# A change to a kernel

A Trainium2 kernel in raw Bass. Each change is traced through the code before it is run; then its result is given, and at the end why.

## The inputs

The reference program's inputs, by name, type and shape:

~~~text
x: float32 [32, 56, 256]
ctx_512: float32 [32, 1500, 64]
L0_attn_ln_w: float32 [256]
L0_attn_ln_b: float32 [256]
L0_attn_in_proj_W: float32 [96, 256]
L0_attn_conv_w: float32 [96, 1, 3]
L0_attn_conv_b: float32 [96]
L0_attn_x_proj_W: float32 [38, 96]
L0_attn_dt_proj_W: float32 [96, 6]
L0_attn_dt_proj_b: float32 [96]
L0_attn_A_log: float32 [96, 16]
L0_attn_D_param: float32 [96]
L0_attn_out_proj_W: float32 [256, 96]
L0_xattn_Wq: float32 [2048, 256]
L0_xattn_w_kc_q: float32 [16, 128, 192]
L0_xattn_w_kc_kv: float32 [16, 128, 64]
L0_xattn_W_qr: float32 [16, 192, 64]
L0_xattn_W_kr: float32 [16, 64, 64]
L0_xattn_Wo: float32 [256, 2048]
L0_ffn_gate_w: float32 [704, 256]
L0_ffn_up_w: float32 [704, 256]
L0_ffn_down_w: float32 [256, 704]
L0_ffn_gate_s: float32 [704]
L0_ffn_up_s: float32 [704]
L0_ffn_down_s: float32 [256]
L1_attn_Wq1: float32 [256, 256]
L1_attn_Wq2: float32 [256, 256]
L1_attn_Wk: float32 [256, 256]
L1_attn_Wv: float32 [256, 256]
L1_attn_Wlam: float32 [256, 16]
L1_attn_Wo: float32 [256, 256]
L1_xattn_Wq: float32 [256, 256]
L1_xattn_Wkv_expand: float32 [512, 64]
L1_xattn_Wout: float32 [256, 256]
L1_ffn_router_w: float32 [256, 32]
L1_ffn_router_bias: float32 [32]
L1_ffn_w_gate: float32 [32, 256, 128]
L1_ffn_w_up: float32 [32, 256, 128]
L1_ffn_w_down: float32 [32, 128, 256]
L1_ffn_sw_gate: float32 [256, 256]
L1_ffn_sw_up: float32 [256, 256]
L1_ffn_sw_down: float32 [256, 256]
~~~

## The kernel

This version passes the check below. Parts that the changes do not touch are left out, as marked.

~~~python
import numpy as np
import concourse.bass as bass
from concourse import mybir
from concourse.alu_op_type import AluOpType as ALU
F32 = mybir.dt.float32
F32R = mybir.dt.float32r
BF16 = mybir.dt.bfloat16
ACT = mybir.ActivationFunctionType
AX = mybir.AxisListType
NSEQ, S, D = 32, 56, 256
T = NSEQ * S
TILE = 2 * S
NT = T // TILE
CHUNK = 8 * S
NCH = T // CHUNK
TPC = CHUNK // TILE
KD = D // 128
EPS = 1e-5
DI, NS, DTR, KW = 96, 16, 6, 3
H = 16
# ... lines 21 to 28 left out
NE, NEX, NG, TOPG, TOPK, IE = 32, 34, 8, 4, 8, 128
# ... lines 30 to 34 left out
        self.sem, self.credit = nc.alloc_semaphore(name), credit
    def at(self, count):
        return count + self.credit
class Chain:
    def __init__(self, nc, name):
        self.sem, self.base, self.n = nc.alloc_semaphore(name), 0, 0
# ... lines 41 to 51 left out
def build(nc, a, out, stages=6):
    cursor = [((nc.sbuf_base + 63) // 64) * 64]
    def sb(name, shape, dt=F32):
        size = int(np.prod(shape[1:])) * (2 if dt == BF16 else 4)
        size = (size + 63) // 64 * 64
        h = nc.alloc_sbuf_tensor_at(name, shape, dt, offset=cursor[0])
        cursor[0] += size
        return h
    def sig(name, credit=0):
        s = Signal(nc, name, credit)
        if credit:
            rings.append(s)
        return s
    rings = []
    ps = nc.alloc_psum_tensor("ps", [128, 8, 512], F32)
    x_tok = sb("x_tok", [TILE, NT, D])
    feat_base = cursor[0]
    x_feat = sb("x_feat", [128, KD, T])
# ... lines 70 to 81 left out
    phase_base = cursor[0]
# ... lines 83 to 112 left out
    cursor[0] = phase_base
    q_all = sb("q_all", [128, H, T], F32R)
# ... lines 115 to 121 left out
    cursor[0] = xn_base
    a_rope = sb("a_rope", [HALFQ, 4, S])
    cursor[0] = m_end
# ... lines 125 to 131 left out
    cursor[0] = feat_base
    a_xlo = sb("a_xlo", [128, KD, T], F32R)
    cursor[0] = after_q
# ... lines 135 to 143 left out
    cursor[0] = feat_base
# ... lines 145 to 148 left out
    cursor[0] = after_q
# ... lines 150 to 159 left out
    f_y = sb("f_y", [TILE, 2, D])
    cursor[0] = phase_base
    n_w = sb("n_w", [128, 4, KD, D])
    n_lam = sb("n_lam", [128, KD, H])
    n_wo = sb("n_wo", [128, KD, D])
    z_wq = sb("z_wq", [128, KD, D])
    z_wkv = sb("z_wkv", [DC, 2 * D])
    z_wo = sb("z_wo", [128, KD, D])
    z_ctx = sb("z_ctx", [DC, T])
# ... lines 169 to 186 left out
    assert cursor[0] <= after_q - 4 * (H // 2) * D, "the last block's output weights lie beyond"
# ... lines 188 to 199 left out
    r_c2 = sb("r_c2", [TILE, NT, NG, NG])
    r_top = sb("r_top", [TILE, NT, 8])
    r_m = sb("r_m", [TILE, NT, NE])
    r_m2 = sb("r_m2", [TILE, NT, NE])
# ... lines 204 to 217 stand in the diff
    x_ld = sig("x_ld")
    tail_rdy = sig("tail_rdy", 2)
    tail_used = sig("tail_used", 2)
    ln_st = sig("ln_st")
# ... lines 222 to 224 left out
    xt_rdy = sig("xt_rdy")
# ... lines 226 to 253 left out
    n_sc, n_sub, n_exp, n_rr, n_p = sig("n_sc", 2), sig("n_sub"), sig("n_exp"), sig("n_rr", 2), sig("n_p")
    n_tr, n_te, n_pvm, n_ye, n_le = sig("n_tr"), sig("n_te", 1), sig("n_pvm", 2), sig("n_ye", 1), sig("n_le")
    r_mm = sig("r_mm", 2)
    r_cp, r_ex, r_sel, r_tr, r_te, r_st = (sig(n) for n in ("r_cp", "r_ex", "r_sel", "r_tr", "r_te", "r_st"))
# ... lines 258 to 264 stand in the diff
    import contextlib
    stack = contextlib.ExitStack()
    block = stack.enter_context(nc.Block())
    def turned(layer, t):
# ... lines 269 to 272 left out
    def _(sp):
        def store_result():
            for c in range(NCH):
                sp.wait_ge(xn_rdy.sem, xn_rdy.at(stages * NT + TPC * (c + 1)))
                sp.dma_start(out.rearrange("(t p) d -> p t d", p=TILE)[:, TPC * c:TPC * c + TPC, :],
                             x_tok[:, TPC * c:TPC * c + TPC, :]).then_inc(out_st.sem, 16)
# ... lines 279 to 292 left out
        with sp.Fori(0, NS // 2) as i:
            for j in range(2):
                n = 2 * i + j
                sp.wait_ge(m_dbu_rdy.sem, m_dbu_rdy.at(n - 1))
                sp.dma_start(m_bb[:, j, :], bc_dram[n].partition_broadcast(DI)).then_inc(m_bld[j].sem, 16)
                sp.wait_ge(m_hc.sem, m_hc.at(n - 1))
                sp.dma_start(m_cc[:, j, :], bc_dram[n + NS].partition_broadcast(DI)).then_inc(m_cld[j].sem, 16)
# ... lines 300 to 341 left out
        for dst, src in ((f_g[:], a["gate_T"].rearrange("(k p) n -> p k n", p=128)),
# ... lines 343 to 346 left out
                         (f_ds[:], a["down_s"].partition_broadcast(TILE))):
# ... lines 348 to 351 left out
        for k, name in enumerate(("N_Wq1", "N_Wq2", "N_Wk", "N_Wv")):
# ... lines 353 to 362 left out
            return
        sp.wait_ge(xt_rdy.sem, xt_rdy.at(4 * NT))
        for dst, src in ((r_w[:], a["router_w"].rearrange("(k p) n -> p k n", p=128)),
                         (r_b[:], a["router_bias"].partition_broadcast(TILE)),
# ... lines 367 to 386 stand in the diff
        ch = Chain(nc, "dve_chain")
        v = nc.vector
        def residual(k, t, bank, mul=1.0):
            dve.wait_ge(tail_rdy.sem, tail_rdy.at((k - 1) * NT + t + 1))
            v.scalar_tensor_tensor(x_tok[:, t, :], x_tok[:, t, :], mul, ps[0:TILE, bank, 0:D],
                                   ALU.mult, ALU.add).then_inc(tail_used.sem, 1)
            dve.wait_ge(tail_used.sem, tail_used.at((k - 1) * NT + t + 1))
            v.bn_stats(ln_stats[:, t, :], x_tok[:, t, :]).then_inc(ln_st.sem, 1)
        def norm(k):
# ... lines 396 to 398 left out
            v.tensor_tensor(ln_d[:], me, mo, ALU.subtract).then_inc(ch.sem, ch.one())
            v.tensor_tensor(ln_b[:], ve, vo, ALU.add).then_inc(ch.sem, ch.one())
            dve.wait_ge(ch.sem, ch.all())
            v.tensor_scalar(ln_mean[:], ln_a[:], 0.5, None, ALU.mult).then_inc(ch.sem, ch.one())
            v.tensor_tensor(ln_sq[:], ln_d[:], ln_d[:], ALU.mult).then_inc(ch.sem, ch.one())
            v.tensor_scalar(ln_b[:], ln_b[:], 1.0 / D, EPS, ALU.mult, ALU.add).then_inc(ch.sem, ch.one())
            dve.wait_ge(ch.sem, ch.all())
            v.scalar_tensor_tensor(ln_var[:], ln_sq[:], 0.25, ln_b[:], ALU.mult, ALU.add).then_inc(std_req.sem, 1)
# ... lines 407 to 409 left out
            for t in range(NT):
                if k == 0 and t >= 2:
                    dve.wait_ge(xt_mm.sem, xt_mm.at(t - 1))
                v.tensor_scalar(xn[:, t % 2, :] if k == 0 else x_tok[:, t, :], x_tok[:, t, :],
                                ln_mean[:, t:t + 1], ln_rstd[:, t:t + 1], ALU.subtract, ALU.mult
# ... lines 415 to 422 left out
        v.tensor_scalar(m_c[:], m_pad[:, :, 0:S], m_cw[:, 0:1], m_cb[:, 0:1], ALU.mult, ALU.add).then_inc(ch.sem, ch.one())
        dve.wait_ge(ch.sem, ch.all())
        v.scalar_tensor_tensor(m_c[:], m_pad[:, :, 1:1 + S], m_cw[:, 1:2], m_c[:], ALU.mult, ALU.add).then_inc(ch.sem, ch.one())
        dve.wait_ge(ch.sem, ch.all())
        v.scalar_tensor_tensor(m_c[:], m_pad[:, :, 2:2 + S], m_cw[:, 2:3], m_c[:], ALU.mult, ALU.add
# ... lines 428 to 433 left out
        v.tensor_scalar(m_a[:], m_a[:], -1.0, None, ALU.mult).then_inc(ch.sem, ch.one())
        dve.wait_ge(ch.sem, ch.all())
        v.tensor_tensor(m_u[:], flat_c, m_t2[:], ALU.mult).then_inc(m_silu.sem, 1)
        dve.wait_ge(m_silu.sem, m_silu.at(1))
        v.tensor_scalar(m_ud[:], m_u[:], m_dp[:, 0:1], None, ALU.mult).then_inc(m_silu.sem, 1)
# ... lines 439 to 444 left out
        v.tensor_tensor(m_t1[:], m_t1[:], m_t2[:], ALU.subtract).then_inc(m_abs.sem, 1)
# ... lines 446 to 450 left out
        v.tensor_tensor(m_t1[:], m_t1[:], m_sq[:], ALU.mult).then_inc(ch.sem, ch.one())
        dve.wait_ge(ch.sem, ch.all())
        v.tensor_tensor(m_sq[:], m_t1[:], m_t1[:], ALU.mult).then_inc(ch.sem, ch.one())
        dve.wait_ge(ch.sem, ch.all())
        v.tensor_scalar(m_ud2[:], m_sq[:], ATANH[-1], None, ALU.mult).then_inc(ch.sem, ch.one())
        for coef in ATANH[-2:0:-1]:
            dve.wait_ge(ch.sem, ch.all())
            v.scalar_tensor_tensor(m_ud2[:], m_ud2[:], coef, m_sq[:], ALU.add, ALU.mult).then_inc(ch.sem, ch.one())
        dve.wait_ge(ch.sem, ch.all())
        v.scalar_tensor_tensor(m_t1[:], m_ud2[:], ATANH[0], m_t1[:], ALU.add, ALU.mult).then_inc(ch.sem, ch.one())
# ... lines 461 to 464 left out
        v.tensor_scalar(flat_delta, m_t2[:], 0.001, None, ALU.mult).then_inc(m_dl.sem, 1)
        dve.wait_ge(m_dl.sem, m_dl.at(1))
        v.tensor_tensor(m_du[:], flat_delta, m_u[:], ALU.mult).then_inc(m_dl.sem, 1)
        with dve.Fori(0, NS // 2) as i:
            for j in range(2):
# ... lines 470 to 473 left out
                v.tensor_tensor_scan(m_h[:, j, :], m_da[:, j, :, :].rearrange("p a b -> p (a b)"), m_dbu[:, j, :],
                                     0.0, ALU.mult, ALU.add).then_inc(m_scan.sem, 1)
                dve.wait_ge(m_scan.sem, m_scan.at(n + 1))
                dve.wait_ge(m_cld[j].sem, m_cld[j].at(16 * (i + 1)))
                v.tensor_tensor(m_h[:, j, :], m_h[:, j, :], m_cc[:, j, :], ALU.mult).then_inc(m_hc.sem, 1)
        with dve.Fori(0, NT // 2) as i:
            for j in range(2):
                residual(1, 2 * i + j, TAIL[j], 2.0)
        norm(1)
        if stages < 2:
# ... lines 484 to 492 stand in the diff
            dve.wait_ge(a_prep_ev.sem, a_prep_ev.at(h + 1))
            v.tensor_tensor(a_wlo[:, j, :, :], ps[:, 6, 0:KD * DCQ].rearrange("p (k n) -> p k n", k=KD),
                            a_whi[:, j, :, :].bitcast(F32), ALU.subtract).then_inc(a_wl.sem, 1)
        for c in range(NCH):
            dve.wait_ge(a_xh.sem, a_xh.at(c + 1))
            cols = slice(CHUNK * c, CHUNK * c + CHUNK)
            v.tensor_tensor(a_xlo[:, :, cols], x_feat[:, :, cols], a_xhi[:, :, cols].bitcast(F32), ALU.subtract
# ... lines 500 to 506 stand in the diff
                    q = c % 2
                    dve.wait_ge(a_qb.sem, a_qb.at(u + 1))
                    dve.wait_ge(a_rt.sem, a_rt.at(u - 1))
                    for k, (half, tab) in enumerate(((0, 0), (1, 1), (1, 2), (0, 3))):
                        ins = v.tensor_tensor(
                            a_prod[:, q, k, :].rearrange("p (b s) -> p b s", s=S),
# ... lines 513 to 526 stand in the diff
                part = slice(4 * KP * r, 4 * KP * r + 4 * KP)
                v.tensor_tensor(b_klo[0:DC, j, part], ps[0:DC, r, 0:4 * KP], b_khi[0:DC, j, part].bitcast(F32),
                                ALU.subtract).then_inc(b_klev.sem, 1)
            for c in range(8):
# ... lines 531 to 538 left out
        def outputs(b, j):
# ... lines 540 to 545 left out
            for g in range(2):
                o = ps[0:TILE, g, 0:4 * (DC + 1)].rearrange("p (i d) -> p i d", i=4)
                v.tensor_tensor(b_ctx[:, j, 4 * g:4 * g + 4, :], o[:, :, 0:DC],
                                b_rs[:, j, 4 * g:4 * g + 4].unsqueeze(2).broadcast_to([TILE, 4, DC]), ALU.mult
# ... lines 550 to 568 left out
        with dve.Fori(0, NCH) as c:
            for b in range(FB):
                q, m = b % 2, (128 if b < 5 else 64)
                dve.wait_ge(f_sl.sem, f_sl.at(FB * c + b + 1))
                if b == 0:
                    dve.wait_ge(tail_rdy.sem, tail_rdy.at(2 * NT + 4 * c))
                v.scalar_tensor_tensor(f_h[0:m, b, :], ps[0:m, 2 + q, 0:CHUNK], f_us[0:m, b:b + 1],
                                       f_act[0:m, q, :], ALU.mult, ALU.mult).then_inc(f_hr.sem, 1)
            ch.enter(c, TPC)
            for s in range(TPC):
                t, j = TPC * c + s, s % 2
                dve.wait_ge(tail_rdy.sem, tail_rdy.at(2 * NT + t + 1))
                v.tensor_tensor(f_y[:, j, :], ps[0:TILE, TAIL[j], 0:D], f_ds[:], ALU.mult).then_inc(ch.sem, ch.one())
# ... lines 582 to 592 left out
        def softmax(base, t, j, ns):
# ... lines 594 to 610 left out
            else:
# ... lines 612 to 617 left out
                v.scalar_tensor_tensor(n_r[:, j, H:2 * H], n_r[:, j, H:2 * H], -1.0, n_l3[:, j, :],
                                       ALU.mult, ALU.mult).then_inc(n_rr.sem, 1)
# ... lines 620 to 664 left out
        step(v.tensor_tensor(c3(r_c2), c3(r_c2), r_lt[:].rearrange("p g e -> p (g e)").unsqueeze(1).broadcast_to(
            [TILE, NT, NG * NG]), ALU.mult))
# ... lines 667 to 669 left out
        step(v.tensor_tensor(r_m[:].rearrange("p t (g e) -> p (t g) e", e=4), quad,
                             f2(r_g3).unsqueeze(2).broadcast_to([TILE, NT * NG, 4]), ALU.mult))
# ... lines 672 to 678 left out
        step(v.tensor_tensor(r_m[:], r_m2[:], r_s[:], ALU.mult))
        step(v.tensor_reduce(r_den[:], r_m[:], AX.X, ALU.add))
        step(v.reciprocal(r_rden[:], r_den[:]))
        step(v.tensor_scalar(r_rden[:], r_rden[:], ROUTED_SCALE, None, ALU.mult))
        v.tensor_tensor(r_m2[:], r_m[:], r_rden[:].unsqueeze(2).broadcast_to([TILE, NT, NE]), ALU.mult
                        ).then_inc(r_sel.sem, 1)
        dve.wait_ge(xn_rdy.sem, xn_rdy.at(6 * NT))
        with dve.Fori(0, NCH) as c:
# ... lines 687 to 696 stand in the diff
    @block.scalar
    def _(act):
        copy = lambda dst, src, **kw: nc.scalar.activation(dst, src, ACT.Copy, **kw)
        ch = Chain(nc, "act_chain")
        def norm(k):
# ... lines 702 to 705 left out
            for p in range(NT // 2):
                act.wait_ge(xt_mm.sem, xt_mm.at(k * NT + 2 * p + 2))
                src = ps[:, XT[p % 2], 0:KD * 2 * TILE].rearrange("p (k n) -> p k n", k=KD)
                cols = slice(2 * TILE * p, 2 * TILE * p + 2 * TILE)
                if k == 0:
                    nc.scalar.activation(x_feat[:, 0, cols], src[:, 0, :], ACT.Identity,
                                         scale=m_lnw[:, 0:1], bias=m_lnb[:, 0:1])
                    nc.scalar.activation(x_feat[:, 1, cols], src[:, 1, :], ACT.Identity,
                                         scale=m_lnw[:, 1:2], bias=m_lnb[:, 1:2]).then_inc(xt_rdy.sem, 2)
                else:
                    copy(x_feat[:, :, cols], src).then_inc(xt_rdy.sem, 2)
# ... lines 717 to 719 left out
        for c in range(NCH):
            act.wait_ge(m_mm.sem, m_mm.at(c + 1))
            copy(m_pad[:, 8 * c:8 * c + 8, 1:1 + S],
# ... lines 723 to 728 left out
        for c in range(NCH):
            act.wait_ge(m_mm.sem, m_mm.at(NCH + c + 1))
            copy(m_dbc[:, CHUNK * c:CHUNK * c + CHUNK], ps[0:DTR + 2 * NS, c, 0:CHUNK]).then_inc(m_dbc_ev.sem, 1)
# ... lines 732 to 735 left out
        with act.Fori(0, NS // 2) as i:
            for j in range(2):
                n = 2 * i + j
                act.wait_ge(m_scan.sem, m_scan.at(n - 1))
                nc.scalar.activation(m_da[:, j, :, 1:S], m_delta[:, :, 1:S], ACT.Exp, scale=m_a[:, bass.ds(n, 1)]
                                     ).then_inc(m_da_rdy.sem, 1)
        act.wait_ge(m_ymm.sem, m_ymm.at(NS))
        with act.Fori(0, NCH) as c:
            for s in range(TPC):
                t, j = TPC * c + s, s % 2
                act.wait_ge(tail_rdy.sem, tail_rdy.at(t - 1))
                copy(m_y[:, j, :], ps[0:DI, c, TILE * s:TILE * s + TILE]).then_inc(m_yev.sem, 1)
# ... lines 748 to 750 left out
        def weights_out(pair, j):
            act.wait_ge(a_prep.sem, a_prep.at(2 * pair + j + 1))
            copy(a_whi[:, j, :, :], ps[:, 6, 0:KD * DCQ].rearrange("p (k n) -> p k n", k=KD))
            for e in range(2):
                copy(a_w2[:, j, :, e, :], ps[0:HALFQ, 7, 0:2 * DC].rearrange("p (k n) -> p k n", k=2))
            copy(w3[64 * j:64 * j + 64, pair, :], ps[64 * j:64 * j + 64, 7, 256:512]).then_inc(a_prep_ev.sem, 1)
        def queries_out(i, last):
# ... lines 758 to 768 stand in the diff
            if c == 0:
                weights_out(0, 0)
        with act.Fori(0, H // 2 - 1) as i:
            queries_out(i, False)
        queries_out(H // 2 - 1, True)
        def keys_out(nb, nj):
            if not (isinstance(nb, int) and nb == 0):
                act.wait_ge(b_st.sem, b_st.at(2 * KC * (nb - 1)))
            for r in range(3):
                act.wait_ge(b_rmm.sem, b_rmm.at(30 * nb + r + 1))
                for e in range(2):
                    ins = copy(b_khi[64 * e:64 * e + 64, nj, 4 * KP * r:4 * KP * r + 4 * KP],
                               ps[0:DC, r, 0:4 * KP])
                ins.then_inc(b_ktev.sem, 1)
        def rows_out(nb, nj):
            for r, n in enumerate((3, 3, 2)):
# ... lines 785 to 793 left out
        def sums_out(b):
            act.wait_ge(b_pv.sem, b_pv.at(KC * (b + 1)))
            if not (isinstance(b, int) and b == 0):
                act.wait_ge(b_otr.sem, b_otr.at(b))
            for g in range(2):
                copy(b_of[:, g, :], ps[0:DC + 1, 6 + g, 0:CHUNK]).then_inc(b_oev.sem, 1)
        def sequence(b, nb, nj):
            if not (isinstance(b, int) and b == 0):
# ... lines 802 to 809 left out
        copy(b_klo[64:128, :, :].rearrange("p a b -> p (a b)"),
             ident[64:128, MROW:MROW + 1].broadcast_to([64, 2 * KC * KP]))
        copy(b_q[64:128, :, :].rearrange("p a b -> p (a b)"), ident[64:128, 0:1].broadcast_to([64, 2 * NQ])
# ... lines 813 to 822 left out
        with act.Fori(0, NT // 2) as i:
            for j in range(2):
                t = 2 * i + j
                act.wait_ge(c_tr.sem, c_tr.at(t + 1))
                act.wait_ge(tail_rdy.sem, tail_rdy.at(NT + t - 1))
# ... lines 828 to 843 left out
        def queries_keys(base, t, j, ns):
# ... lines 845 to 852 left out
            copy(n_kf[:, j, :, :], ps[:, 1, 0:2 * TILE].rearrange("p (q n) -> p q n", n=TILE)).then_inc(n_ke.sem, 1)
# ... lines 854 to 857 left out
        def vals(base, t, j):
# ... lines 859 to 862 left out
            for e in range(2):
                ins = copy(vdst[:, :, :, e, HD * e:HD * e + HD], vsrc[:, :, :, e, :])
            ins.then_inc(n_ve.sem, 1)
        def turned_out(layer, t, g):
            act.wait_ge(n_tr.sem, n_tr.at(turned(layer, t) + g + 1))
            copy(n_pt[:, g, :], ps[0:S, 2 - 2 * (g % 2), 0:CHUNK]).then_inc(n_te.sem, 1)
# ... lines 869 to 872 left out
        def finish(layer, t, j, ns, ahead):
# ... lines 874 to 882 left out
            act.wait_ge(tail_rdy.sem, tail_rdy.at((3 + layer) * NT + t - 1))
            copy(n_yt[:, j, :, :], ps[:, 1, 256:256 + 2 * TILE].rearrange("p (k n) -> p k n", k=2)).then_inc(n_ye.sem, 1)
        act.wait_ge(n_zero.sem, n_zero.at(3))
        for layer, ns in ((0, 2), (1, 1)):
# ... lines 887 to 898 left out
                    finish(layer, t, j, ns, True)
                    vals(base, t + 2, j)
            finish(layer, NT - 2, 0, ns, True)
            finish(layer, NT - 1, 1, ns, False)
# ... lines 903 to 925 stand in the diff
        p = nc.gpsimd
        ch = Chain(nc, "pool_chain")
        p.memset(m_pad[:, :, 0:1], 0.0).then_inc(m_padz.sem, 1)
        p.memset(m_pad[:, :, S + 1:S + 2], 0.0).then_inc(m_padz.sem, 1)
        p.memset(m_da[:, :, :, 0:1], 0.0).then_inc(m_padz.sem, 1)
        pool.wait_ge(m_dl.sem, m_dl.at(2))
        with pool.Fori(0, NS // 2) as i:
            for j in range(2):
# ... lines 934 to 936 left out
                p.tensor_tensor(m_dbu[:, j, :], m_du[:], m_bb[:, j, :], ALU.mult).then_inc(m_dbu_rdy.sem, 1)
        if stages < 2:
            return
        with pool.Fori(0, H // 2) as i:
            for j in range(2):
                for c in range(NCH):
# ... lines 943 to 945 left out
                    p.tensor_tensor(a_rot[:, q, 0, :], a_prod[:, q, 0, :], a_prod[:, q, 1, :], ALU.subtract)
                    p.tensor_tensor(a_rot[:, q, 1, :], a_prod[:, q, 2, :], a_prod[:, q, 3, :], ALU.add
                                    ).then_inc(a_rt.sem, 1)
        def prepare(nb, nj):
# ... lines 950 to 952 left out
            p.tensor_tensor(b_tmp[:, :, 0:hd], kv[:, :, hd:DC], b_rope[:, 1, :, 0:hd], ALU.mult).then_inc(ch.sem, ch.one())
            p.tensor_tensor(b_tmp[:, :, hd:DC], kv[:, :, 0:hd], b_rope[:, 1, :, hd:DC], ALU.mult).then_inc(ch.sem, ch.one())
            pool.wait_ge(ch.sem, ch.all())
            p.tensor_tensor(kv, kv, b_rope[:, 0, :, :], ALU.mult).then_inc(ch.sem, ch.one())
            pool.wait_ge(ch.sem, ch.all())
            if not (isinstance(nb, int) and nb == 0):
                pool.wait_ge(b_pv.sem, b_pv.at(KC * (nb - 1)))
            p.tensor_tensor(b_kvr[:, nj, :, 0:DC], kv, b_tmp[:], ALU.add).then_inc(b_kvr_rdy.sem, 1)
            p.tensor_copy(b_q[0:DC, nj, :].rearrange("p (h s) -> p h s", s=S), q_all[0:DC, :, bass.ds(S * nb, S)]
# ... lines 962 to 981 left out
        def stationary(base, t, j, ns):
            pool.wait_ge(n_vp.sem, n_vp.at(base + t - 1))
            if ns == 2:
                p.tensor_copy(n_xf[:, j, :, :], x_feat[:, :, bass.ds(TILE * t, TILE)]).then_inc(n_xfr.sem, 1)
            else:
                p.tensor_copy(n_xf[0:DC, j, 0, :], z_ctx[:, bass.ds(TILE * t, TILE)]).then_inc(n_xfr.sem, 1)
            pool.wait_ge(n_ke.sem, n_ke.at(base + t + 1))
            pool.wait_ge(n_sc.sem, n_sc.at(base + t - 1))
            for half in range(2):
                for e in range(2):
                    ins = p.tensor_tensor(n_km[:, j, 2 * half + e, :, :],
                                          n_kf[:, j, half, S * e:S * e + S].unsqueeze(1).broadcast_to([128, 8, S]),
                                          n_hm[:].unsqueeze(2).broadcast_to([128, 8, S]), ALU.mult)
            ins.then_inc(n_kmr.sem, 1)
        def weigh(base, t, j, ns):
            pool.wait_ge(n_rr.sem, n_rr.at(base + t + 1))
            e4 = n_e[:, j, 0:2 * ns * CHUNK].rearrange("p (h k) -> p h k", k=S)
            p.tensor_tensor(e4, e4, n_r[:, j, 0:ns * H].unsqueeze(2).broadcast_to([TILE, ns * H, S]), ALU.mult
                            ).then_inc(n_p.sem, 1)
        for layer, ns in ((0, 2), (1, 1)):
# ... lines 1002 to 1004 left out
            if layer == 0:
                pool.wait_ge(xt_rdy.sem, xt_rdy.at(4 * NT))
# ... lines 1007 to 1018 left out
        pool.wait_ge(xt_rdy.sem, xt_rdy.at(6 * NT))
        p.memset(e_z[:], 0.0).then_inc(e_zr.sem, 1)
        with pool.Fori(0, NT // 2) as i:
            for j in range(2):
# ... lines 1023 to 1036 stand in the diff
        def take_waits():
            pe.sem_inc(pe_passed.sem, 1)
        def norm(k):
            if k == stages:
                return
            for t in range(NT):
                pe.wait_ge(xn_rdy.sem, xn_rdy.at(k * NT + t + 1))
                if t >= 4 or k:
                    pe.wait_ge(xt_rdy.sem, xt_rdy.at(k * NT + t - t % 2 - 2))
# ... lines 1046 to 1053 left out
        for c in range(NCH):
            pe.wait_ge(xt_rdy.sem, xt_rdy.at(TPC * (c + 1)))
            for k in range(KD):
                ins = mm(ps[0:DI, c, 0:CHUNK], m_in[:, k, :], x_feat[:, k, CHUNK * c:CHUNK * c + CHUNK],
# ... lines 1058 to 1061 left out
        for c in range(NCH):
            mm(ps[0:DTR + 2 * NS, c, 0:CHUNK], m_xp[:], m_u[:, CHUNK * c:CHUNK * c + CHUNK],
               start=True, stop=True).then_inc(m_mm.sem, 1)
        for c in range(NCH):
            pe.wait_ge(m_dbc_ev.sem, m_dbc_ev.at(c + 1))
            mm(ps[0:DI, 4 + c, 0:CHUNK], m_dt[:], m_dbc[0:DTR, CHUNK * c:CHUNK * c + CHUNK],
               start=True, stop=True).then_inc(m_mm.sem, 1)
        pe.wait_ge(m_silu.sem, m_silu.at(2))
        for c in range(NCH):
            mm(ps[0:DI, c, 0:CHUNK], ident[0:DI, 0:DI], m_ud[:, CHUNK * c:CHUNK * c + CHUNK],
               start=True, stop=False, skip_group_check=True)
        def add_state(n, j, last):
            pe.wait_ge(m_hc.sem, m_hc.at(n + 1))
            for c in range(NCH):
                ins = mm(ps[0:DI, c, 0:CHUNK], ident[0:DI, 0:DI], m_h[:, j, CHUNK * c:CHUNK * c + CHUNK],
                         start=False, stop=last, skip_group_check=True)
# ... lines 1078 to 1084 left out
        with pe.Fori(0, NT // 2) as i:
            for j in range(2):
# ... lines 1087 to 1089 left out
                mm(ps[0:TILE, TAIL[j], 0:D], m_y[:, j, :], m_out[:], start=True, stop=True).then_inc(tail_rdy.sem, 1)
# ... lines 1091 to 1093 left out
        pe.wait_ge(xt_rdy.sem, xt_rdy.at(2 * NT))
        def join(pair, j):
# ... lines 1096 to 1098 left out
            for k in range(KD):
                mm(ps[:, 6, DCQ * k:DCQ * k + DCQ], a_wq[:, j, 128 * k:128 * k + 128], a_wkq[:, j, :],
                   start=True, stop=True)
            for k in range(2):
                mm(ps[0:HALFQ, 7, DC * k:DC * k + DC], a_wqr[:, j, HALFQ * k:HALFQ * k + HALFQ], a_wkr[:, j, :],
                   start=True, stop=True)
            mm(ps[64 * j:64 * j + 64, 7, 256:512], a_wkv[:, j, :], a_wo[:, j, :], start=True, stop=True
               ).then_inc(a_prep.sem, 1)
        def latent(i, j, c):
# ... lines 1108 to 1111 left out
            cols = slice(CHUNK * c, CHUNK * c + CHUNK)
            for half in range(2):
                rows = slice(HALFQ * half, HALFQ * half + HALFQ)
                parts = [(w[:, j, k, rows], x[:, k, cols]) for k in range(KD)
                         for w, x in ((a_whi, a_xhi), (a_whi, a_xlo), (a_wlo, a_xhi))]
# ... lines 1117 to 1144 stand in the diff
            take_waits()
            for r in range(3):
                for q in range(4):
                    ins = nc.tensor.transpose(ps[0:DC, r, KP * q:KP * q + KP], b_kvr[:, nj, 4 * r + q, 0:DC],
                                              ident[0:KP, 0:KP])
                ins.then_inc(b_rmm.sem, 1)
        def row_scores(nb, nj, i, outputs_before):
            pe.wait_ge(b_q_rdy.sem, b_q_rdy.at(nb + 1))
            for r in range(3):
# ... lines 1154 to 1159 left out
                mm(ps[0:TILE, r, 0:4 * KP], b_q[0:MROW, nj, TILE * i:TILE * i + TILE],
# ... lines 1161 to 1170 left out
        def maxima_rows(nb, nj):
            pe.wait_ge(b_mxc.sem, b_mxc.at(nb + 1))
            for r, n in enumerate((3, 3, 2)):
                for q in range(n):
                    ins = mm(ps[0:1, r, TILE * q:TILE * q + TILE], b_mx[:, nj, 3 * r + q:3 * r + q + 1],
                             ident[0:TILE, 0:TILE], start=True, stop=True)
                ins.then_inc(b_rmm.sem, 1)
        def key_scores(b, j, c):
            for g in range(2):
                pe.wait_ge(b_exp.sem, b_exp.at(2 * KC * b + 2 * c + g - 2))
                bank = ps[0:KP, 3 + (2 * c + g) % 3, 0:CHUNK]
                mm(bank, b_khi[:, j, KP * c:KP * c + KP],
                   q_all[:, 8 * g:8 * g + 8, bass.ds(S * b, S)], start=True, stop=False)
                mm(bank, b_klo[:, j, KP * c:KP * c + KP],
# ... lines 1185 to 1193 left out
        def sequence(b, j, nb, first=False):
# ... lines 1195 to 1223 left out
        with pe.Fori(0, NT // 2) as i:
# ... lines 1225 to 1232 left out
            for j in range(2):
# ... lines 1234 to 1239 left out
                ins.then_inc(tail_rdy.sem, 1)
# ... lines 1241 to 1243 left out
        pe.wait_ge(xt_rdy.sem, xt_rdy.at(3 * NT))
        pe.wait_ge(w_ld[2].sem, w_ld[2].at(7 * 16))
        with pe.Fori(0, NCH) as c:
# ... lines 1247 to 1258 left out
            for s in range(TPC):
                pe.wait_ge(tail_used.sem, tail_used.at(2 * NT + TPC * c + s - 1))
# ... lines 1261 to 1264 left out
                ins.then_inc(tail_rdy.sem, 1)
# ... lines 1266 to 1317 left out
        def attend(layer, t, j, ahead):
# ... lines 1319 to 1354 left out
            for k in range(KD):
                ins = mm(ps[0:TILE, 7, 0:D], n_yt[:, j, k, :], wo[:, k, :], start=k == 0, stop=k == KD - 1)
            ins.then_inc(tail_rdy.sem, 1)
# ... lines 1358 to 1360 left out
        for layer, ns in ((0, 2), (1, 1)):
# ... lines 1362 to 1364 left out
            pe.wait_ge(xt_rdy.sem, xt_rdy.at((4 + layer) * NT))
# ... lines 1366 to 1384 left out
        with pe.Fori(0, NT // 2) as i:
            for j in range(2):
                t = 2 * i + j
                pe.wait_ge(r_cp.sem, r_cp.at(t + 1))
                for k in range(KD):
                    ins = mm(ps[0:TILE, 0, bass.ds(NE * t, NE)], r_xf[:, j, k, :], r_w[:, k, :],
# ... lines 1391 to 1393 left out
        for c in range(NCH):
            for s in range(TPC):
                ins = nc.tensor.transpose(ps[0:NE, c, TILE * s:TILE * s + TILE], r_m2[:, TPC * c + s, :],
                                          ident[0:TILE, 0:TILE])
# ... lines 1398 to 1420 stand in the diff
                mm(ps[:, 4 + g, 0:CHUNK], e_z[:, 0:128], e_z[:], start=True, stop=False, skip_group_check=True)
            gate_up(0, 0)
            with pe.Fori(0, NEX // 2 - 1) as i:
# ... lines 1424 to 1427 left out
            gate_up(NEX - 1, 1)
            down(NEX - 2, 0)
            down(NEX - 1, 1, True)
            pe.wait_ge(e_yev.sem, e_yev.at(2 * (c + 1)))
            for s in range(TPC):
                pe.wait_ge(tail_used.sem, tail_used.at(5 * NT + TPC * c + s - 1))
                for g in range(2):
                    ins = nc.tensor.transpose(ps[0:TILE, 6 + s % 2, 128 * g:128 * g + 128],
                                              e_y[:, g, TILE * s:TILE * s + TILE], ident[:])
                ins.then_inc(tail_rdy.sem, 1)
# ... lines 1438 to 1443 left out
def _tables():
    sq, cq = _rope(S, DCQ)
    ropeq = np.stack([cq[:, :HALFQ].T, sq[:, :HALFQ].T, cq[:, HALFQ:].T, sq[:, HALFQ:].T], axis=1)
# ... lines 1447 to 1450 left out
    return {"c_ident": np.eye(128, dtype=np.float32),
# ... lines 1452 to 1455 left out
            "c_ones": np.ones((NEX - NE, T), np.float32)}
# ... lines 1457 to 1498 left out
~~~

## The check

Each version is built for the chip and then run in the instruction-level simulator with its race detector on. The run must end, and the outputs must be finite and agree with the reference within bounds. A version can fail by a data race, a semaphore race, a deadlock, NaN or inf, wrong values, a read of memory that it has not written, or a refusal by the build. The simulator fills memory that was never written with NaN and refuses most reads of bytes that still belong to an earlier tile.

## Change 1, to the kernel above

~~~diff
--- before.py
+++ after.py
@@ -204,14 +204,24 @@
     r_den = sb("r_den", [TILE, NT])
     r_rden = sb("r_rden", [TILE, NT])
     r_wt = sb("r_wt", [NEX, T])
+    cursor[0] = phase_base
+    e_xhi = sb("e_xhi", [128, KD, T], F32R)
     e_wgu = sb("e_wgu", [128, 2, 2 * D])
     e_wd = sb("e_wd", [128, 2, D])
+    e_guhi = sb("e_guhi", [128, 2, 2 * D], F32R)
+    e_gulo = sb("e_gulo", [128, 2, 2 * D], F32R)
+    e_dhi = sb("e_dhi", [128, 2, D], F32R)
+    e_dlo = sb("e_dlo", [128, 2, D], F32R)
     e_tw = sb("e_tw", [128, 2, CHUNK])
     e_act = sb("e_act", [128, 2, CHUNK])
-    e_aw = sb("e_aw", [128, 2, CHUNK])
+    e_up = sb("e_up", [128, 2, CHUNK])
     e_h = sb("e_h", [128, 2, CHUNK])
+    e_hhi = sb("e_hhi", [128, 2, CHUNK], F32R)
+    e_hlo = sb("e_hlo", [128, 2, CHUNK], F32R)
     e_z = sb("e_z", [1, CHUNK])
     e_y = sb("e_y", [128, 2, CHUNK])
+    cursor[0] = feat_base
+    e_xlo = sb("e_xlo", [128, KD, T], F32R)
     bc_dram = nc.dram_tensor("bc_rows", (2 * NS, T), F32, kind="Internal").ap()
     ctx_dram = nc.dram_tensor("ctx_rows", (T, H, DC), F32, kind="Internal").ap()
     rw_dram = nc.dram_tensor("route_rows", (NEX, T), F32, kind="Internal").ap()
@@ -258,7 +268,10 @@
     e_ld = [sig(f"e_ld{j}") for j in range(2)]
     e_tld = [sig(f"e_tld{j}") for j in range(2)]
     e_dld = [sig(f"e_dld{j}") for j in range(2)]
-    e_gu, e_sl, e_awr, e_hr, e_dn = sig("e_gu", 2), sig("e_sl", 2), sig("e_awr", 2), sig("e_hr", 2), sig("e_dn", 2)
+    e_xh, e_xl = sig("e_xh"), sig("e_xl")
+    e_guh, e_gul, e_dh, e_dl = sig("e_guh"), sig("e_gul"), sig("e_dh"), sig("e_dl")
+    e_gu, e_sl, e_upr, e_hr, e_dn = sig("e_gu", 2), sig("e_sl", 2), sig("e_upr", 2), sig("e_hr", 2), sig("e_dn", 2)
+    e_hh, e_hl = sig("e_hh"), sig("e_hl", 2)
     e_yev, e_zr = sig("e_yev", 1), sig("e_zr")
     pe_passed = sig("pe_passed")
     out_st = sig("out_st")
@@ -367,20 +380,35 @@
                          (r_lt[:], a["c_lower"].partition_broadcast(TILE))):
             sp.dma_start(dst, src).then_inc(w_ld[5].sem, 16)
         sp.dma_start(r_wt[NE:NEX, :], a["c_ones"]).then_inc(w_ld[5].sem, 16)
+        def load_weights(c, e, j):
+            u = NEX * c + e
+            if not isinstance(u, int):
+                sp.wait_ge(e_gul.sem, e_gul.at(u - 1))
+            sp.dma_start(e_wgu[:, j, :], a["W_exp"][e][:, 0:2 * D]).then_inc(e_ld[j].sem, 16)
+            if not isinstance(u, int):
+                sp.wait_ge(e_dl.sem, e_dl.at(u - 1))
+            sp.dma_start(e_wd[:, j, :], a["W_exp"][e][:, 2 * D:3 * D]).then_inc(e_dld[j].sem, 16)
+        def load_routing(c, e, j):
+            sp.wait_ge(e_upr.sem, e_upr.at(NEX * c + e - 1))
+            sp.dma_start(e_tw[:, j, :], rw_dram[e, bass.ds(CHUNK * c, CHUNK)].partition_broadcast(128)
+                         ).then_inc(e_tld[j].sem, 16)
+        sp.wait_ge(xt_rdy.sem, xt_rdy.at(6 * NT))
+        for j in range(2):
+            load_weights(0, j, j)
         sp.wait_ge(r_te.sem, r_te.at(NCH))
         sp.dma_start(rw_dram, r_wt[:]).then_inc(r_st.sem, 16)
         sp.wait_ge(r_st.sem, r_st.at(16))
-        with sp.Fori(0, NCH) as c:
+        for j in range(2):
+            load_routing(0, j, j)
+        with sp.Fori(1, NEX // 2) as i:
+            for j in range(2):
+                load_routing(0, 2 * i + j, j)
+                load_weights(0, 2 * i + j, j)
+        with sp.Fori(1, NCH) as c:
             with sp.Fori(0, NEX // 2) as i:
                 for j in range(2):
-                    u = NEX * c + 2 * i + j
-                    sp.wait_ge(e_gu.sem, e_gu.at(u - 1))
-                    sp.dma_start(e_wgu[:, j, :], a["W_exp"][2 * i + j][:, 0:2 * D]).then_inc(e_ld[j].sem, 16)
-                    sp.wait_ge(e_awr.sem, e_awr.at(u - 1))
-                    sp.dma_start(e_tw[:, j, :], rw_dram[2 * i + j, bass.ds(CHUNK * c, CHUNK)].partition_broadcast(128)
-                                 ).then_inc(e_tld[j].sem, 16)
-                    sp.wait_ge(e_dn.sem, e_dn.at(u - 1))
-                    sp.dma_start(e_wd[:, j, :], a["W_exp"][2 * i + j][:, 2 * D:3 * D]).then_inc(e_dld[j].sem, 16)
+                    load_routing(c, 2 * i + j, j)
+                    load_weights(c, 2 * i + j, j)
         store_result()
     @block.vector
     def _(dve):
@@ -484,9 +512,9 @@
             return
         dve.wait_ge(w_ld[1].sem, w_ld[1].at(16))
         def query_rest(i, v_):
-            j, c = v_ // NCH, v_ % NCH
+            j, c = v_ // NCH % 2, v_ % NCH
             dve.wait_ge(a_qhi.sem, a_qhi.at(8 * i + v_ + 1))
-            rest = q_all[64:128, 2 * i + j, CHUNK * c:CHUNK * c + CHUNK]
+            rest = q_all[64:128, 2 * i + v_ // NCH, CHUNK * c:CHUNK * c + CHUNK]
             v.tensor_tensor(rest, ps[64:128, 4 + c % 2, 0:CHUNK], rest.bitcast(F32), ALU.subtract
                             ).then_inc(a_qev.sem, 1)
         def weights_rest(h, j):
@@ -500,7 +528,7 @@
                             ).then_inc(a_xl.sem, 1)
             if c == 0:
                 weights_rest(0, 0)
-        def rotate(i, last):
+        def rotate(i, first=False, last=False):
             for j in range(2):
                 for c in range(NCH):
                     u = 8 * i + 4 * j + c
@@ -513,14 +541,16 @@
                             ps[0:HALFQ, 2 * q + half, 0:CHUNK].rearrange("p (b s) -> p b s", s=S),
                             a_rope[:, tab, :].unsqueeze(1).broadcast_to([HALFQ, 8, S]), ALU.mult)
                     ins.then_inc(a_pr.sem, 1)
-                    if c == 2 and not (last and j == 1):
+                    if j or c > 1 or not first:
+                        query_rest(i, 4 * j + c - 2)
+                    if c == 1 and not (last and j == 1):
                         weights_rest(2 * i + j + 1, 1 - j)
-                    if j or c:
-                        query_rest(i, 4 * j + c - 1)
-            query_rest(i, 7)
-        with dve.Fori(0, H // 2 - 1) as i:
-            rotate(i, False)
-        rotate(H // 2 - 1, True)
+        rotate(0, first=True)
+        with dve.Fori(1, H // 2 - 1) as i:
+            rotate(i)
+        rotate(H // 2 - 1, last=True)
+        query_rest(H // 2 - 1, 6)
+        query_rest(H // 2 - 1, 7)
         def maxima(b, j, done=None):
             for r in range(3):
                 dve.wait_ge(b_ktev.sem, b_ktev.at(3 * b + r + 1))
@@ -687,10 +717,18 @@
             with dve.Fori(0, NEX // 2) as i:
                 for j in range(2):
                     u = NEX * c + 2 * i + j
-                    dve.wait_ge(e_awr.sem, e_awr.at(u + 1))
-                    dve.wait_ge(e_dn.sem, e_dn.at(u - 1))
-                    v.tensor_tensor(e_h[:, j, :], e_aw[:, j, :], ps[:, 2 + j, 0:CHUNK], ALU.mult
-                                    ).then_inc(e_hr.sem, 1)
+                    dve.wait_ge(e_gu.sem, e_gu.at(u + 1))
+                    dve.wait_ge(e_tld[j].sem, e_tld[j].at(8 * (u - j) + 16))
+                    dve.wait_ge(e_hr.sem, e_hr.at(u - 1))
+                    v.tensor_tensor(e_up[:, j, :], ps[:, 2 + j, 0:CHUNK], e_tw[:, j, :], ALU.mult
+                                    ).then_inc(e_upr.sem, 1)
+                    dve.wait_ge(e_sl.sem, e_sl.at(u + 1))
+                    dve.wait_ge(e_upr.sem, e_upr.at(u + 1))
+                    dve.wait_ge(e_hl.sem, e_hl.at(u - 1))
+                    v.tensor_tensor(e_h[:, j, :], e_up[:, j, :], e_act[:, j, :], ALU.mult).then_inc(e_hr.sem, 1)
+                    dve.wait_ge(e_hh.sem, e_hh.at(u + 1))
+                    v.tensor_tensor(e_hlo[:, j, :], e_h[:, j, :], e_hhi[:, j, :].bitcast(F32), ALU.subtract
+                                    ).then_inc(e_hl.sem, 1)
             for s in range(TPC):
                 residual(6, TPC * c + s, 6 + s % 2)
         norm(6)
@@ -758,11 +796,12 @@
             for j in range(2):
                 for c in range(NCH):
                     u = 8 * i + 4 * j + c
+                    if c == 0 and not (last and j == 1):
+                        weights_out(i + j, 1 - j)
                     act.wait_ge(a_qq.sem, a_qq.at(u + 1))
                     copy(q_all[:, 2 * i + j, CHUNK * c:CHUNK * c + CHUNK], ps[:, 4 + c % 2, 0:CHUNK]
                          ).then_inc(a_qhi.sem, 1)
-                    if c == 0 and not (last and j == 1):
-                        weights_out(i + j, 1 - j)
+        act.wait_ge(xt_rdy.sem, xt_rdy.at(2 * NT))
         for c in range(NCH):
             cols = slice(CHUNK * c, CHUNK * c + CHUNK)
             copy(a_xhi[:, :, cols], x_feat[:, :, cols]).then_inc(a_xh.sem, 1)
@@ -903,23 +942,54 @@
             norm(4 + layer)
         if stages < 6:
             return
+        def gate_up_leading(u, j):
+            act.wait_ge(e_ld[j].sem, e_ld[j].at(8 * (u - j) + 16))
+            act.wait_ge(e_gu.sem, e_gu.at(u - 1))
+            copy(e_guhi[:, j, :], e_wgu[:, j, :]).then_inc(e_guh.sem, 1)
+        def down_leading(u, j):
+            act.wait_ge(e_dld[j].sem, e_dld[j].at(8 * (u - j) + 16))
+            act.wait_ge(e_dn.sem, e_dn.at(u - 1))
+            copy(e_dhi[:, j, :], e_wd[:, j, :]).then_inc(e_dh.sem, 1)
+        def expert(u, j, last=False):
+            act.wait_ge(e_gu.sem, e_gu.at(u + 1))
+            act.wait_ge(e_hr.sem, e_hr.at(u - 1))
+            nc.scalar.activation(e_act[:, j, :], ps[:, j, 0:CHUNK], ACT.Silu).then_inc(e_sl.sem, 1)
+            if not last:
+                gate_up_leading(u + 2, j)
+            act.wait_ge(e_hr.sem, e_hr.at(u + 1))
+            act.wait_ge(e_dn.sem, e_dn.at(u - 1))
+            copy(e_hhi[:, j, :], e_h[:, j, :]).then_inc(e_hh.sem, 1)
+            if not (last and j == 1):
+                down_leading(u + 1, 1 - j)
+        def outputs_out(c):
+            act.wait_ge(e_dn.sem, e_dn.at(NEX * (c + 1)))
+            act.wait_ge(tail_rdy.sem, tail_rdy.at(5 * NT + TPC * c))
+            for g in range(2):
+                copy(e_y[:, g, :], ps[:, 4 + g, 0:CHUNK]).then_inc(e_yev.sem, 1)
+        act.wait_ge(xt_rdy.sem, xt_rdy.at(6 * NT))
+        for c in range(NCH):
+            cols = slice(CHUNK * c, CHUNK * c + CHUNK)
+            copy(e_xhi[:, :, cols], x_feat[:, :, cols]).then_inc(e_xh.sem, 1)
+        gate_up_leading(0, 0)
+        gate_up_leading(1, 1)
+        down_leading(0, 0)
         act.wait_ge(r_mm.sem, r_mm.at(NT))
         nc.scalar.activation(r_m[:].rearrange("p a b -> p (a b)"), ps[0:TILE, 0, :], ACT.Exp, scale=-1.0
                              ).then_inc(r_ex.sem, 1)
         for c in range(NCH):
             act.wait_ge(r_tr.sem, r_tr.at(c + 1))
             copy(r_wt[0:NE, CHUNK * c:CHUNK * c + CHUNK], ps[0:NE, c, 0:CHUNK]).then_inc(r_te.sem, 1)
-        with act.Fori(0, NCH) as c:
+        with act.Fori(0, NCH - 1) as c:
             with act.Fori(0, NEX // 2) as i:
                 for j in range(2):
-                    u = NEX * c + 2 * i + j
-                    act.wait_ge(e_gu.sem, e_gu.at(u + 1))
-                    act.wait_ge(e_awr.sem, e_awr.at(u - 1))
-                    nc.scalar.activation(e_act[:, j, :], ps[:, j, 0:CHUNK], ACT.Silu).then_inc(e_sl.sem, 1)
-            act.wait_ge(e_dn.sem, e_dn.at(NEX * (c + 1)))
-            act.wait_ge(tail_rdy.sem, tail_rdy.at(5 * NT + TPC * c))
-            for g in range(2):
-                copy(e_y[:, g, :], ps[:, 4 + g, 0:CHUNK]).then_inc(e_yev.sem, 1)
+                    expert(NEX * c + 2 * i + j, j)
+            outputs_out(c)
+        with act.Fori(0, NEX // 2 - 1) as i:
+            for j in range(2):
+                expert(NEX * (NCH - 1) + 2 * i + j, j)
+        for j in range(2):
+            expert(NEX * NCH - 2 + j, j, last=True)
+        outputs_out(NCH - 1)
         norm(6)
     @block.gpsimd
     def _(pool):
@@ -1023,14 +1093,28 @@
                 t = 2 * i + j
                 pool.wait_ge(r_mm.sem, r_mm.at(t - 1))
                 p.tensor_copy(r_xf[:, j, :, :], x_feat[:, :, bass.ds(TILE * t, TILE)]).then_inc(r_cp.sem, 1)
-        with pool.Fori(0, NCH) as c:
-            with pool.Fori(0, NEX // 2) as i:
-                for j in range(2):
-                    u = NEX * c + 2 * i + j
-                    pool.wait_ge(e_sl.sem, e_sl.at(u + 1))
-                    pool.wait_ge(e_tld[j].sem, e_tld[j].at(8 * (u - j) + 16))
-                    pool.wait_ge(e_hr.sem, e_hr.at(u - 1))
-                    p.tensor_tensor(e_aw[:, j, :], e_act[:, j, :], e_tw[:, j, :], ALU.mult).then_inc(e_awr.sem, 1)
+        pool.wait_ge(r_cp.sem, r_cp.at(NT))
+        for c in range(NCH):
+            pool.wait_ge(e_xh.sem, e_xh.at(c + 1))
+            cols = slice(CHUNK * c, CHUNK * c + CHUNK)
+            p.tensor_tensor(e_xlo[:, :, cols], x_feat[:, :, cols], e_xhi[:, :, cols].bitcast(F32), ALU.subtract
+                            ).then_inc(e_xl.sem, 1)
+        def gate_up_rest(u, j):
+            pool.wait_ge(e_guh.sem, e_guh.at(u + 1))
+            p.tensor_tensor(e_gulo[:, j, :], e_wgu[:, j, :], e_guhi[:, j, :].bitcast(F32), ALU.subtract
+                            ).then_inc(e_gul.sem, 1)
+        def down_rest(u, j):
+            pool.wait_ge(e_dh.sem, e_dh.at(u + 1))
+            p.tensor_tensor(e_dlo[:, j, :], e_wd[:, j, :], e_dhi[:, j, :].bitcast(F32), ALU.subtract
+                            ).then_inc(e_dl.sem, 1)
+        gate_up_rest(0, 0)
+        gate_up_rest(1, 1)
+        down_rest(0, 0)
+        with pool.Fori(0, NEX * NCH // 2 - 1) as i:
+            for j in range(2):
+                gate_up_rest(2 * i + j + 2, j)
+                down_rest(2 * i + j + 1, 1 - j)
+        down_rest(NEX * NCH - 1, 1)
     @block.tensor
     def _(pe):
         mm = nc.tensor.matmul
@@ -1117,28 +1201,30 @@
                 for n, (w, x) in enumerate(parts):
                     ins = mm(ps[0:HALFQ, 2 * q + half, 0:CHUNK], w, x, start=n == 0, stop=n == len(parts) - 1)
             ins.then_inc(a_qb.sem, 1)
-        def query(i, j, c):
-            u, q = 8 * i + 4 * j + c, c % 2
+        def query(i, v_):
+            u, j, q = 8 * i + v_, v_ // NCH % 2, v_ % 2
             pe.wait_ge(a_rt.sem, a_rt.at(u + 1))
             pe.wait_ge(a_qev.sem, a_qev.at(u - 1))
             for half in range(2):
                 ins = mm(ps[:, 4 + q, 0:CHUNK], a_w2[:, j, half, :, :].rearrange("p e d -> p (e d)"),
                          a_rot[:, q, half, :], start=half == 0, stop=half == 1)
             ins.then_inc(a_qq.sem, 1)
-        def two_heads(i, last):
+        def two_heads(i, first=False, last=False):
             for u in range(2 * NCH):
                 latent(i, u // NCH, u % NCH)
-                if u:
-                    query(i, (u - 1) // NCH, (u - 1) % NCH)
+                if u >= 2 or not first:
+                    query(i, u - 2)
                 if u == 1:
                     join(i, 1)
                 if u == NCH + 1 and not last:
                     join(i + 1, 0)
-            query(i, 1, NCH - 1)
         join(0, 0)
-        with pe.Fori(0, H // 2 - 1) as i:
-            two_heads(i, False)
-        two_heads(H // 2 - 1, True)
+        two_heads(0, first=True)
+        with pe.Fori(1, H // 2 - 1) as i:
+            two_heads(i)
+        two_heads(H // 2 - 1, last=True)
+        query(H // 2 - 1, 6)
+        query(H // 2 - 1, 7)
         def key_transposes(nb, nj):
             pe.wait_ge(b_kvr_rdy.sem, b_kvr_rdy.at(nb + 1))
             pe.wait_ge(b_row.sem, b_row.at(3 * nb))
@@ -1398,23 +1484,28 @@
             ins.then_inc(r_tr.sem, 1)
         pe.wait_ge(r_te.sem, r_te.at(NCH))
         pe.wait_ge(e_zr.sem, e_zr.at(1))
+        pe.wait_ge(e_xl.sem, e_xl.at(NCH))
         with pe.Fori(0, NCH) as c:
             def gate_up(e, j):
                 u = NEX * c + e
-                pe.wait_ge(e_ld[j].sem, e_ld[j].at(8 * (u - j) + 16))
+                pe.wait_ge(e_gul.sem, e_gul.at(u + 1))
                 pe.wait_ge(e_sl.sem, e_sl.at(u - 1))
-                pe.wait_ge(e_hr.sem, e_hr.at(u - 1))
+                pe.wait_ge(e_upr.sem, e_upr.at(u - 1))
                 for w in range(2):
-                    for k in range(KD):
-                        ins = mm(ps[:, 2 * w + j, 0:CHUNK], e_wgu[:, j, D * w + 128 * k:D * w + 128 * k + 128],
-                                 x_feat[:, k, bass.ds(CHUNK * c, CHUNK)], start=k == 0, stop=k == KD - 1)
+                    cols = [slice(D * w + 128 * k, D * w + 128 * k + 128) for k in range(KD)]
+                    parts = [(m[:, j, cols[k]], x[:, k, bass.ds(CHUNK * c, CHUNK)]) for k in range(KD)
+                             for m, x in ((e_guhi, e_xhi), (e_guhi, e_xlo), (e_gulo, e_xhi))]
+                    for n, (m, x) in enumerate(parts):
+                        ins = mm(ps[:, 2 * w + j, 0:CHUNK], m, x, start=n == 0, stop=n == len(parts) - 1)
                 ins.then_inc(e_gu.sem, 1)
             def down(e, j, last=False):
-                pe.wait_ge(e_dld[j].sem, e_dld[j].at(8 * (NEX * c + e - j) + 16))
-                pe.wait_ge(e_hr.sem, e_hr.at(NEX * c + e + 1))
+                pe.wait_ge(e_dl.sem, e_dl.at(NEX * c + e + 1))
+                pe.wait_ge(e_hl.sem, e_hl.at(NEX * c + e + 1))
                 for g in range(2):
-                    ins = mm(ps[:, 4 + g, 0:CHUNK], e_wd[:, j, 128 * g:128 * g + 128], e_h[:, j, :],
-                             start=False, stop=last, skip_group_check=True)
+                    parts = ((e_dhi, e_hhi), (e_dhi, e_hlo), (e_dlo, e_hhi))
+                    for n, (m, h) in enumerate(parts):
+                        ins = mm(ps[:, 4 + g, 0:CHUNK], m[:, j, 128 * g:128 * g + 128], h[:, j, :],
+                                 start=False, stop=last and n == 2, skip_group_check=True)
                 ins.then_inc(e_dn.sem, 1)
             pe.wait_ge(e_yev.sem, e_yev.at(2 * c))
             for g in range(2):
~~~

### Trace

1. The hunks, in order.
- Allocation: the expert tiles move to `phase_base`, with new hi/lo tiles in F32R, `e_up`, and `e_xlo` at `feat_base` over `x_feat`.
- Signals: `e_xh`, `e_xl`, `e_guh`, `e_gul`, `e_dh`, `e_dl`, `e_hh` (credit 0), `e_upr`, `e_hl` (credit 2). `e_awr` is removed.
- SP: `load_weights` and `load_routing`; experts 0 and 1 are loaded early.
- DVE: `query_rest` lags two steps, and `weights_rest` moves to c=1.
- DVE experts: `e_up`, `e_h`, `e_hlo`, PSUM bank 2+j.
- ACT: `weights_out` moves before the query copy, and a wait on `xt_rdy` is added.
- ACT experts: hi copies, Silu from bank j, last chunk peeled.
- Pool: the lo parts `e_xlo`, `e_gulo`, `e_dlo`.
- PE: `query` lags two steps (banks 4 and 5).
- PE experts: three-part matmuls into banks 0 to 5.

2. Space and overlap. From `phase_base`: 14336 + 4096 + 2048 + 8192 + 4096 + 6×3584 + 1792 + 3584 = 59648 bytes. `q_all` at the same base takes 114688, so the total does not grow. Do the tiles reach the live `r_*` tiles? Their placement is in lines left out. `r_w` is loaded at `xt_rdy.at(4 * NT)`, while the `n_`/`z_` tiles are live, so it lies outside them. Those tiles take 23680 printed bytes. Their index ranges imply `n_km` 14336, `n_e` 14336, three tiles of 1792 and at least 3584 for `n_pt`. That is 61312 or more, above 59648. The first writes from SP, ACT and Pool each follow `xt_rdy.at(6 * NT)`, which is the end of norm 5.

3. `e_xlo` over `x_feat`. The earlier readers are ACT's `e_xhi` copy of chunk c and Pool's `r_xf` copies. `e_xh.at(c + 1)` orders the first and `pool.wait_ge(r_cp.sem, r_cp.at(NT))` the second. Both tensors have shape [128,2,1792] and 4-byte elements, so chunk c writes only its own columns. Chunk c+1 still reads `x_feat` bytes. PE now reads `e_xhi` and `e_xlo` under those names after `e_xl.at(NCH)`, and its old `x_feat` read is gone.

4. Negative indices. `query(i, -2)` gives u=8i−2, j=(−1)%2=1, q=0. `query_rest(i, -2)` gives c=2 and head 2i−1, and waits `a_qhi.at(8i−1)`. For i=1 that is head 1, chunk 2, unit 6, which is correct. Pair 0 skips both calls through `first`. Pair 7 ends with units 62 and 63 called explicitly. Each engine covers 64 units.

5. Is `a_w2[:, 1]` overwritten while the late queries read it? On PE, `query(i, -1)` stands before `join(i, 1)` at u=1. `query(i, 3)` stands before `join(i + 1, 0)` at u=5. The Trainium skill, "TensorE: Matmul & The Clock Gate", states that matmuls start and end in program order. So `a_prep` fires after those reads, and `weights_out` waits on `a_prep.at(2 * pair + j + 1)`. The same chain covers `a_whi`, and `a_prep_ev` extends it to `a_wlo`. Bank 4+q is rewritten after `a_qev.at(u - 1)`, which is the DVE read of unit u−2.

6. Is there a cycle in the query phase? The waits inside `latent`, `join` and Pool's rotation are left out. The printed waits run as follows.
- PE step u issues query u−2. It needs rotation u−2 and rest u−4, and DVE does that rest in step u−2.
- DVE step u needs latent u, then ACT's copy u−2, which needs query u−2.
- ACT's `weights_out(i, 1)` comes after copy 8i−1 and needs the join at PE step 1.
- DVE's `weights_rest(2i+1)` in step 1 follows `query_rest(i, -1)`, whose copy ACT has already made.
- At step 5 the join follows `query(i, 3)`, which needs rest 8i+1 from DVE step 3.

No arrow points to a later step, and those from PE point only to earlier ones.

7. Expert loads. For u=0 and u=1 `isinstance(u, int)` skips the waits. From u=2, `e_gul.at(u - 1)` is at least 1 and means Pool finished reading slot j for u−2. ACT's read came before that through `e_guh`. `e_wd` is guarded the same way by `e_dl.at(u - 1)`. `e_tw` is guarded by `e_upr.at(u - 1)`, which is 1 against credit 2 at u=0. The counts `8 * (u - j) + 16` are 16 for u=0 and 1, 32 for u=2 and 3, and 1088 for u=135 (68 loads). The next load on a semaphore is issued only after its consumer passed the previous wait, so one DMA per semaphore is in flight.

8. Slot reuse.
- `e_guhi` for u waits `e_gu.at(u - 1)`. Gate-up u−2 had waited `e_gul`, so Pool's read is finished too. `e_gulo` follows through `e_guh`.
- `e_dhi` and `e_dlo` use `e_dn.at(u - 1)` the same way.
- `e_act` and `e_up` wait `e_hr.at(u - 1)`.
- `e_h` waits `e_hl.at(u - 1)`, and that instruction had waited `e_hh`, ACT's read.
- `e_hhi` waits `e_dn.at(u - 1)` and `e_hr.at(u + 1)`, which lies behind `e_hl` of u−2.
- The removed DVE wait on `e_dn` is replaced for `e_hlo` by `e_hh.at(u + 1)`.
- The same-engine read of `e_up` has `e_upr.at(u + 1)`, and that of `e_h` goes through ACT.
- Bank j is read only by ACT and bank 2+j only by DVE. PE rewrites them after `e_sl.at(u - 1)` and `e_upr.at(u - 1)`.

9. Is there a cycle among the experts? Pool runs gu0, gu1, d0, gu2, d1, gu3 and so on. The PE loop body is left out; the printed ends give gate-up u+1 before down u.
- ACT `expert(u)` needs the load of u+2. SP issues it after `e_up` of u, gu-rest u and, one step earlier, d-rest u−1. `e_up` of u waits only for gate-up u, routing u and `e_h` of u−2, and in DVE's order it stands behind `e_hlo` of u−1, which needs `e_hh` from the earlier `expert(u−1)`. D-rest u−1 needs the end of `expert(u−2)`.
- `down_leading(u + 1)` needs down u−1, which needs d-rest u−1 and `e_hl` of u−1, both earlier.
- At the chunk edge, `expert(33)` needs load 35 (`e_up` 33), load `e_wd` 34 (d-rest 32) and down 32. Down 33 needs d-rest 33, behind gu-rest 34 from `expert(32)`. `outputs_out(0)` then releases PE.
- At the end, Pool's loop i=0..66 reaches gu135 and d134, then d135. ACT runs 102..133 in the loop, and 134 gives `down_leading(135, 1)`. All counts reach 136.
- At the start, ACT's leading copies depend only on SP's early loads, which precede `r_te`.

No wait is left unmet.

10. Operands and values. Pool touches SBUF only. DVE takes one PSUM input in `e_up`, and its two-input SBUF operations start at partition 0. Each matmul writes 448 columns into one bank. Banks 0 to 3 start with `start=n == 0`, and banks 4 and 5 keep the `e_z` start. DMAs write only F32 tiles, so none casts. Whether a Pool `tensor_tensor` may write float32r, the Trainium skill does not say; this stays a small build risk, as do the added semaphores and loop registers. The product hi·hi + hi·lo + lo·hi drops only the lo·lo term, and up × routing × Silu(gate) is the earlier product regrouped.

11. Weighing. No certain fault was found. The residual risks are a build refusal (step 10) and an overlap or a wait in lines left out (steps 2 and 6). The riskiest new access is the in-place write of `e_xlo` over `x_feat`. It is closed by `pool.wait_ge(r_cp.sem, r_cp.at(NT))` together with `e_xh.at(c + 1)`. The version is expected to pass.

Verdict before the run: it passes the check (chance of passing: 77 in 100).

### Result

The version passed the check.

## Why change 1 passed

A near version failed with a data race:

~~~text
RaceCondition: Single-core race (core 0)
WRITE(e_xlo_190) without proper synchronization with prior op READ(x_feat_50) which is Pool instruction #530, but this WRITE is only synchronized with Pool instructions through #529.
Prior Instruction I-4197 :  PL TensorCopy out=[dt.float32@r_xf_159_set:[[448, 128], [1, 224]]] in=[dt.float32@x_feat_50_set:R[Pool_tmp_4202][[3584, 128], [1792, 2], [1, 112]]]  update:S[r_cp]++1
[cut]
~~~

From that version to this one:

~~~diff
--- before.py
+++ after.py
@@ -1094,4 +1094,5 @@
                 pool.wait_ge(r_mm.sem, r_mm.at(t - 1))
                 p.tensor_copy(r_xf[:, j, :, :], x_feat[:, :, bass.ds(TILE * t, TILE)]).then_inc(r_cp.sem, 1)
+        pool.wait_ge(r_cp.sem, r_cp.at(NT))
         for c in range(NCH):
             pool.wait_ge(e_xh.sem, e_xh.at(c + 1))
~~~

The change lays `e_xlo` at `feat_base`, over `x_feat`, and Pool writes it in place. Pool's router copies `p.tensor_copy(r_xf[:, j, :, :], x_feat[...])` read the same bytes just before. The kernel before the change never overwrote `x_feat` in this stage, so those copies needed no guard there.

The rule comes from the message: a write on Pool must be ordered by a wait or an explicit drain behind the earlier Pool reads of its bytes, and program order on Pool does not count. `pool.wait_ge(r_cp.sem, r_cp.at(NT))` supplies that order. `r_cp` has credit 0 and each of the 16 copies adds 1, so the wait passes only after the last copy completes.

The near version lacks this line. Its message names `WRITE(e_xlo_190)` against `READ(x_feat_50)` in I-4197, the copy into `r_xf` that updates `r_cp`, synchronized only through Pool instruction #529 while the read is #530. The remaining `e_xh` wait covers ACT's reads only.

The Trainium skill, "GPSIMD Engine Reference", states that consecutive Pool instructions are no barrier between Q7 cores, so that an instruction reading partitions which a different core wrote in the instruction before can read stale bytes. Here both instructions start at partition 0 and span 128 partitions, so each core keeps its own 16. The checker is stricter than that statement, and harm on a chip is not run.

The trace in hindsight. Step 3 decided it: it named `pool.wait_ge(r_cp.sem, r_cp.at(NT))` for the `r_xf` copies, the line whose absence gives the near version's race. Step 11 ranked that write as the riskiest.

Step 2 inferred the sizes of `n_km`, `n_e` and `n_pt` from index ranges, and the placement of the `r_*` tiles, which stands in lines left out, from the point at which `r_w` is loaded. Step 6 left the waits in `latent`, `join` and Pool's rotation unseen, and step 9 inferred PE's left-out loop body.

The pass settles these doubts for the build and the simulator: the float32r write on Pool and the added semaphores were accepted, and no overlap or deadlock appeared. It settles nothing about the chip.

To carry over. When a change places a new tile over a live one and writes it in place, list every earlier reader under the old name, including those on the writing engine. Check that each reader's last read of the bytes is covered by a wait, or on the writing engine by an explicit drain, before the first write of those bytes.
